# A change to a kernel

A Trainium2 kernel in raw Bass. Each change is traced through the code before it is run; then its result is given, and at the end why.

## The inputs

The reference program's inputs, by name, type and shape:

~~~text
x: float32 [2048, 256]
adj: int32 [2048, 2048]
L0_gnn_in_W: float32 [256, 256]
L0_gnn_in_b: float32 [256]
L0_gnn_out_W: float32 [256, 256]
L0_gnn_out_b: float32 [256]
L0_gnn_r_W: float32 [256, 768]
L0_gnn_r_b: float32 [256]
L0_gnn_z_W: float32 [256, 768]
L0_gnn_z_b: float32 [256]
L0_gnn_h_W: float32 [256, 768]
L0_gnn_h_b: float32 [256]
L0_gnn_o1_W: float32 [256, 256]
L0_gnn_o1_b: float32 [256]
L0_gnn_o2_W: float32 [256, 256]
L0_gnn_o2_b: float32 [256]
L1_gnn_w_self: float32 [256, 256]
L1_gnn_w_neigh: float32 [256, 256]
~~~

## The kernel

This version passes the check below. Parts that the changes do not touch are left out, as marked.

~~~python
from contextlib import ExitStack
import concourse.bass as bass
from concourse import mybir
ALU = mybir.AluOpType
ACT = mybir.ActivationFunctionType
AX = mybir.AxisListType
F32 = mybir.dt.float32
F16 = mybir.dt.float16
I32 = mybir.dt.int32
P = 128
N = 2048
D = 256
STEPS = 5
TILES = N // P
CHUNK = 512
CHUNKS = N // CHUNK
PER_CHUNK = CHUNK // P
FT = D // P
KT = 3 * FT
UNITS = 3 * FT
R, Z, H = 0, 1, 2
HI, LO = 0, 1
EPS = 1e-5
STATE_SCALE = 2.0 ** 11
TH_SCALE = 2.0 ** 15
EXP_MASK = 0x7F800000
MANT = 2.0 ** 23
RSQRT_GUESS = 0x5F3759DF
def gnn_kernel(nc, x, adj, in_W, in_b, out_W, out_b, r_W, r_b, z_W, z_b, h_W, h_b,
               o1_W, o1_b, o2_W, o2_b, w_self, w_neigh, out):
    ctx = ExitStack()
    with ctx:
        ctx.enter_context(nc.allow_non_contiguous_dma(reason="biases as columns, 256 numbers each"))
        def sb(name, shape, dt):
            return ctx.enter_context(nc.sbuf_tensor(name, shape, dt))
        def sem(name):
            return ctx.enter_context(nc.semaphore(name))
# ... lines 38 to 45 left out
        ident = sb("ident", [P, P], F32)
# ... lines 47 to 74 left out
        DB = D + 1
# ... lines 76 to 82 left out
        head_n = late[:, 12288:14336].rearrange("p (w g d) -> p w g d", w=4, g=FT)
# ... lines 84 to 86 left out
        wsum_all = late[:, 16128:16384]
# ... lines 88 to 97 left out
        psum = ctx.enter_context(nc.psum_tensor("psum", [P, 8, CHUNK], F32))
        bank = [psum[:, i, :] for i in range(8)]
# ... lines 100 to 141 left out
        state_new = sem("state_new")
# ... lines 143 to 148 left out
        ones_ready = sem("ones_ready")
# ... lines 150 to 152 left out
        head_scaled = sem("head_scaled")
        head_turned = sem("head_turned")
# ... lines 155 to 160 left out
        th_split = sem("th_split")
        norm_ready = sem("norm_ready")
        h2t_hi = sem("h2t_hi")
        h2t_split = sem("h2t_split")
        wsum_summed = sem("wsum_summed")
        wsum_ready = sem("wsum_ready")
        th_summed = sem("th_summed")
        th_ready = sem("th_ready")
        o2_summed = sem("o2_summed")
        o2_taken = sem("o2_taken")
        h2_ready = sem("h2_ready")
        h2_turned = sem("h2_turned")
# ... lines 173 to 179 left out
        N_WEIGHT_DMAS = 3 + 2 + 2
        DEG_SPLIT = 1152
        def chunk_of(c):
            return slice(c * CHUNK, (c + 1) * CHUNK)
        def adj_moving(g, jt, c):
            if g < FT:
                return AT16[:, PER_CHUNK * c:PER_CHUNK * (c + 1), jt, :]
            return A16[:, jt, chunk_of(c)]
        def uv_slot(c, g):
            return c % 2 if g == 0 else g + 1
        GROUPS = [(Z, 0, 4), (Z, 1, 5), (R, 0, 6), (R, 1, 7), (H, 0, 4), (H, 1, 5)]
        G = len(GROUPS)
        UV = 2 * FT
        TH_BANKS = [(0, 1), (2, 3)]
        OUT_BANKS = [6, 7, 4, 5]
        H2_BANKS = [(0, 1), (2, 4), (5, 0), (1, 2)]
        TURNS = [(0, 1), (2, 3), (0, 1), (6, 7)]
        DEG_BANKS = [6, 7, 6, 7, 4, 5, 6, 7]
        X_SLOT = [0, 0, 1, 1]
        X_BANKS = [0, 6, 2, 0]
        TURN_AT, COMBINE_AT, SCALE_AT, BACK_AT, LOW_AT = 1, 2, 3, 4, 5
        def unit_at(slot, stage):
            return [slot - stage] if 0 <= slot - stage < UNITS else []
        DEG_SLOTS = {9: 0, 10: 1, 13: 2}
        PRODUCTS = {s: [(2, range(s - 1, s))] for s in range(4, TILES)}
        PRODUCTS[3] = [(2, range(0, 3))]
        for s, piece in enumerate([(0, range(0, 4)), (0, range(4, 8)), (0, range(8, 12)), (0, range(12, TILES)),
                                   (3, range(0, 8)), (1, range(0, 4)), (1, range(4, 8))], 7):
            PRODUCTS[s].append(piece)
        CAST_IN = {s: [s + 1] for s in range(5)}
        CAST_IN[5] = [6, 7]
        CAST_IN.update({s: [s + 2] for s in range(6, TILES - 2)})
        PRODUCTS_LEFT = [(1, range(8, TILES)), (2, [TILES - 1]), (3, range(8, TILES))]
        block = ctx.enter_context(nc.Block())
        @block.sync
        def _(sp):
            for c in range(CHUNKS):
                sp.dma_start(xs[:, 4 * c:4 * c + 4, :],
                             x[chunk_of(c), :].rearrange("(t p) d -> p t d", p=P)).then_inc(x_loaded[c], 16)
            def load_gate_weights():
                for q, src in enumerate((r_W, z_W, h_W)):
                    sp.dma_start(wst[:, 2 * q:2 * q + 2, :],
                                 src.rearrange("(m p) k -> p m k", p=P)).then_inc(weights_loaded, 16)
                for s, (src, b) in enumerate(((in_W, in_b), (out_W, out_b))):
                    sp.dma_start(inw[:, s, :, 0:D],
                                 src.rearrange("(k p) d -> p k d", p=P)).then_inc(weights_loaded, 16)
                    sp.dma_start(inw[:, s, :, D:DB],
                                 b.rearrange("(k p a) -> p k a", p=P, a=1)).then_inc(weights_loaded, 16)
            for it in range(TILES):
                if it >= 2:
                    sp.wait_ge(adj_cast, it - 1)
                sp.dma_start(a_in[:, it % 2, :], adj[it * P:(it + 1) * P, :]).then_inc(adj_loaded[it % 2], 16)
                if it == 0:
                    load_gate_weights()
                if it == 3:
                    for q, src in enumerate((r_b, z_b, h_b)):
                        sp.dma_start(gate_b[:, 2 * q:2 * q + 2],
                                     src.rearrange("(m p) -> p m", p=P)).then_inc(biases_loaded, 16)
                    sp.dma_start(o1b[:, :], o1_b.rearrange("(m p) -> p m", p=P)).then_inc(biases_loaded, 16)
            sp.wait_ge(uv_summed, STEPS * CHUNKS * UV)
            for w, src in enumerate((o1_W, o2_W, w_self, w_neigh)):
                sp.dma_start(head_n[:, w, :, :], src.rearrange("(g p) d -> p g d", p=P)).then_inc(head_loaded, 16)
            sp.dma_start(o2b_all, o2_b.rearrange("(a d) -> a d", a=1).broadcast_to([P, D])).then_inc(head_loaded, 16)
            for c in range(CHUNKS):
                sp.dma_start(xr[:, 4 * c:4 * c + 4, :],
                             x[chunk_of(c), :].rearrange("(t p) d -> p t d", p=P)).then_inc(xr_loaded, 16)
            for b in range(2 * CHUNKS):
                sp.wait_ge(out_ready, b + 1)
                sp.dma_start(out[2 * b * P:(2 * b + 2) * P, :].rearrange("(t p) d -> p t d", p=P),
                             x1[:, 2 * b:2 * b + 2, :]).then_inc(stored, 16)
            sp.wait_ge(stored, 16 * 2 * CHUNKS)
        @block.gpsimd
        def _(pool):
            nc.gpsimd.memset(ident[:, :], 0.0).then_inc(ident_zeroed, 1)
            nc.gpsimd.memset(ones16[:, :], 1.0)
            pool.wait_ge(ident_zeroed, 1)
            nc.gpsimd.affine_select(out=ident[:, :], in_=ident[:, :], compare_op=ALU.not_equal, fill=1.0,
                                    base=0, pattern=[[-1, P]], channel_multiplier=1).then_inc(ident_ready, 1)
            pool.wait_ge(ident_ready, 1)
            nc.gpsimd.tensor_copy(ident16[:, :], ident[:, :]).then_inc(ident16_ready, 1)
            left = slice(0, DEG_SPLIT)
            nc.gpsimd.memset(deg_out[:, left], 0.0).then_inc(deg_added, 1)
            for it in range(TILES):
                for c in range(CHUNKS):
                    if X_SLOT[c] == it:
                        pool.wait_ge(h0_ready, c + 1)
                        rows = slice(4 * c, 4 * c + 4)
                        nc.gpsimd.tensor_scalar(state_n[:, HI, rows, :], xs[:, rows, :], STATE_SCALE, None,
                                                ALU.mult).then_inc(h0_hi, 1)
                pool.wait_ge(adj_cast, it + 1)
                pool.wait_ge(deg_added, it + 1)
                nc.gpsimd.tensor_tensor(deg_out[:, left], deg_out[:, left], A16[:, it, left],
                                        ALU.add).then_inc(deg_added, 1)
            pool.wait_ge(uv_summed, STEPS * CHUNKS * UV)
            pool.wait_ge(uv_used, STEPS * CHUNKS - 1)
            nc.gpsimd.memset(ones32, 1.0).then_inc(ones_ready, 1)
            pool.wait_ge(head_loaded, 16 * 5)
            pool.wait_ge(xr_loaded, 16 * CHUNKS)
            for t in range(TILES):
                nc.gpsimd.tensor_tensor(xr[:, t, :], xr[:, t, :], o2b_all, ALU.add).then_inc(xb_ready, 1)
        @block.scalar
        def _(act):
            def cast(it):
                act.wait_ge(adj_loaded[it % 2], 16 * (it // 2 + 1))
                if it == TILES - 4:
                    act.wait_ge(x_turned, CHUNKS)
                    act.wait_ge(node_split, 2 * CHUNKS)
                nc.scalar.activation(A16[:, it, :], a_in[:, it % 2, :], ACT.Copy,
                                     accum_out=deg_col[:, it:it + 1]).then_inc(adj_cast, 1)
            cast(0)
            for it in range(TILES):
                for c in range(CHUNKS):
                    if X_SLOT[c] == it:
                        b = X_BANKS[c]
                        act.wait_ge(x_turned, c + 1)
                        nc.scalar.activation(state_t[:, :, chunk_of(c)], psum[:, b:b + 2, :],
                                             ACT.Copy).then_inc(state_new, FT)
                for ahead in CAST_IN.get(it, ()):
                    cast(ahead)
                for u in unit_at(it, TURN_AT):
# ... lines 300 to 302 left out
                    nc.scalar.activation(wt[:, u % 2, :, :], bank[0].rearrange("p (k n) -> p k n", k=4),
                                         ACT.Copy).then_inc(wt_ready, 1)
                for u in unit_at(it, COMBINE_AT):
                    act.wait_ge(w_combined, u + 1)
                    nc.scalar.activation(wst[:, u, 0:2 * D].rearrange("p (i d) -> p i d", i=2), psum[:, 6:8, 0:D],
                                         ACT.Copy)
                    nc.scalar.activation(c_gate[:, u, :], psum[:, 6:8, D], ACT.Copy).then_inc(cw_ready, 1)
                for u in unit_at(it, BACK_AT):
                    q, m = divmod(u, FT)
# ... lines 312 to 315 left out
                    nc.scalar.activation(W16[:, HI, q, 4:6, cols],
                                         bank[3][:, 0:2 * P].rearrange("p (k n) -> p k n", n=P),
                                         ACT.Copy).then_inc(w_hi, 1)
                if it in DEG_SLOTS:
                    c = DEG_SLOTS[it]
                    act.wait_ge(deg_maxed, c + 1)
                    nc.scalar.activation(deg_in[:, chunk_of(c)], bank[DEG_BANKS[c]],
                                         ACT.Copy).then_inc(deg_ready, 1)
            for i in range(CHUNKS - 1, 2 * CHUNKS):
                act.wait_ge(deg_maxed, i + 1)
                dst = deg_in[:, chunk_of(i)] if i < CHUNKS else deg_out[:, chunk_of(i - CHUNKS)]
                nc.scalar.activation(dst, bank[DEG_BANKS[i]], ACT.Copy).then_inc(deg_ready, 1)
            def split_state(t, c):
                for f in range(FT):
                    act.wait_ge(state_new, t * (CHUNKS * FT) + FT * c + f + 1)
                    nc.scalar.activation(ss[:, HI, f, :], state_t[:, f, chunk_of(c)], ACT.Copy,
                                         scale=k_scale[:, 0:1]).then_inc(s_hi, 1)
            def split_uv(t, c, g):
                act.wait_ge(uv_summed, t * (CHUNKS * UV) + UV * c + g + 1)
                user = c - 1 if g == 0 else c
                if user >= 1:
                    act.wait_ge(uv_used, t * CHUNKS + user)
                nc.scalar.activation(uv[:, uv_slot(c, g), HI, :], bank[g], ACT.Copy,
                                     scale=u_scale[:, 0:1]).then_inc(uv_hi, 1)
            def split_nodes(t, c):
                for j, b in enumerate(TURNS[c]):
                    act.wait_ge(turned, t * (2 * CHUNKS) + 2 * c + j + 1)
                    nc.scalar.activation(state_n[:, HI, 4 * c + 2 * j:4 * c + 2 * j + 2, :],
                                         bank[b].rearrange("p (t d) -> p t d", d=D), ACT.Copy,
                                         scale=STATE_SCALE).then_inc(node_hi, 1)
            def switch_on(t, c, n):
                q, m, b = GROUPS[n]
                u = FT * q + m
                act.wait_ge(gate_biased, t * (CHUNKS * G) + G * c + n + 1)
                dst = zt[:, m, :] if q == Z else bank[b]
                nc.scalar.activation(dst, bank[b], ACT.Tanh if q == H else ACT.Sigmoid,
                                     bias=gate_b[:, u:u + 1], scale=inv[:, u:u + 1]).then_inc(gate_on, 1)
            def split_rs(t, c):
                act.wait_ge(gate_summed, t * (CHUNKS * G) + G * c + 4)
                for f in range(FT):
                    act.wait_ge(rs_ready, t * (CHUNKS * FT) + FT * c + f + 1)
                    nc.scalar.activation(ss[:, HI, f, :], bank[6 + f], ACT.Copy,
                                         scale=k_scale[:, 0:1]).then_inc(rs_hi, 1)
            def split_final(c):
                act.wait_ge(state_new, STEPS * CHUNKS * FT + FT * (c + 1))
                nc.scalar.activation(fin[:, c, HI, :, :], state_t[:, :, chunk_of(c)], ACT.Copy,
                                     scale=STATE_SCALE).then_inc(final_hi, 1)
            def turned_heads():
                act.wait_ge(head_scaled, 1)
                for w in range(3):
                    act.wait_ge(head_turned, w + 1)
                    nc.scalar.activation(head_t[:, HI, w, :, :], bank[w].rearrange("p (k d) -> p k d", k=FT),
                                         ACT.Copy, scale=head_scale[:, w:w + 1]).then_inc(head_hi, 1)
                act.wait_ge(head_turned, 4)
                act.wait_ge(uv_used, STEPS * CHUNKS)
                nc.scalar.activation(neigh_t, bank[3].rearrange("p (k d) -> p k d", k=FT),
                                     ACT.Copy).then_inc(neigh_ready, 1)
            def hidden_on(c):
                for g, b in enumerate(TH_BANKS[c % 2]):
                    act.wait_ge(th_summed, FT * c + g + 1)
                    nc.scalar.activation(bank[b], bank[b], ACT.Tanh, bias=o1b[:, g:g + 1],
                                         scale=head_inv[:, 0:1]).then_inc(th_ready, 1)
                for g, b in enumerate(TH_BANKS[c % 2]):
                    act.wait_ge(th_ready, FT * c + g + 1)
                    nc.scalar.activation(th[:, HI, g, chunk_of(c)], bank[b], ACT.Copy,
                                         scale=TH_SCALE).then_inc(th_hi, 1)
            def step(t, final):
                for c in range(CHUNKS):
                    last = c == CHUNKS - 1
                    if not last:
                        split_uv(t, c + 1, 0)
                    for n in range(4):
                        switch_on(t, c, n)
                        if last and n < 3:
                            split_final(n) if final else split_nodes(t, n)
                    split_rs(t, c)
                    if not last:
                        split_uv(t, c + 1, 1)
                    elif final:
                        turned_heads()
                        hidden_on(0)
                    switch_on(t, c, 4)
                    switch_on(t, c, 5)
                    if not last:
                        split_state(t, c + 1)
                        split_uv(t, c + 1, 2)
                        split_uv(t, c + 1, 3)
                if not final:
                    split_state(t + 1, 0)
                    split_nodes(t, CHUNKS - 1)
                    for g in range(UV):
                        split_uv(t + 1, 0, g)
            act.wait_ge(u_scale_ready, 1)
            for g in range(UV):
                split_uv(0, 0, g)
            act.wait_ge(scales_ready, 1)
            act.wait_ge(biases_loaded, 16 * 4)
            split_state(0, 0)
            with act.Fori(0, STEPS - 1) as t:
                step(t, False)
            step(STEPS - 1, True)
            split_final(CHUNKS - 1)
            for c in range(1, CHUNKS):
                hidden_on(c)
            act.wait_ge(wsum_summed, 1)
            nc.scalar.activation(wsum_all, bank[3][:, 0:D], ACT.Copy).then_inc(wsum_ready, 1)
            def normalise(c):
                act.wait_ge(norm_ready, c // 2 + 1)
                for j in range(4 * c, 4 * c + 4):
                    ins = nc.scalar.activation(h2[:, j, :], x1[:, j, :], ACT.Relu, bias=shift[:, j:j + 1],
                                               scale=rstd[:, j:j + 1])
                ins.then_inc(h2_ready, 1)
            def turned_h2(c):
                for f, b in enumerate(H2_BANKS[c]):
                    act.wait_ge(h2_turned, FT * c + f + 1)
                    nc.scalar.activation(h2t[:, HI, f, chunk_of(c)], bank[b], ACT.Copy,
                                         scale=STATE_SCALE).then_inc(h2t_hi, 1)
            def park(c):
                act.wait_ge(h2col_ready, c + 1)
                for b in range(2 * c, 2 * c + 2):
                    act.wait_ge(self_summed, b + 1)
                    nc.scalar.activation(h2[:, 2 * b:2 * b + 2, :],
                                         bank[OUT_BANKS[b % 4]].rearrange("p (t d) -> p t d", d=D),
                                         ACT.Copy, scale=head_inv[:, 2:3]).then_inc(self_parked, 1)
            normalise(0)
            normalise(1)
            turned_h2(0)
            turned_h2(1)
            normalise(2)
            normalise(3)
            park(0)
            turned_h2(2)
            turned_h2(3)
            for c in range(1, CHUNKS):
                park(c)
        @block.vector
        def _(dve):
            chain = [0]
            def link(ins):
                chain[0] += 1
                ins.then_inc(dve_chain, 1)
                dve.wait_ge(dve_chain, chain[0])
            def inverse_root(sl):
# ... lines 459 to 469 left out
            def power_of_two(dst, src, exponent):
                link(nc.vector.tensor_scalar(dst.bitcast(I32), src.bitcast(I32), EXP_MASK, None, ALU.bitwise_and))
                link(nc.vector.tensor_scalar(dst.bitcast(I32), dst.bitcast(I32), -1.0, (exponent + 254) * MANT,
                                             ALU.mult, ALU.add))
# ... lines 474 to 555 left out
            def split_final(c):
                dve.wait_ge(final_hi, c + 1)
                nc.vector.scalar_tensor_tensor(fin[:, c, LO, :, :], state_t[:, :, chunk_of(c)], STATE_SCALE,
                                               fin[:, c, HI, :, :], ALU.mult, ALU.subtract).then_inc(final_split, 1)
            def max_heads():
                dve.wait_ge(head_loaded, 16 * 5)
                nc.vector.tensor_reduce(head_max, head_n[:, 0:3, :, :].rearrange("p w g d -> p w (g d)"), AX.X,
                                        ALU.max, apply_absolute_value=True).then_inc(head_maxed, 1)
            def scale_heads():
                dve.wait_ge(head_max_summed, 1)
                link(nc.vector.tensor_scalar(head_max, bank[3][:, 0:3], 2.0 ** -100, None, ALU.max))
                power_of_two(head_scale, head_max, 14)
                link(nc.vector.reciprocal(head_inv, head_scale))
                nc.vector.tensor_scalar(head_inv[:, 1:2], head_inv[:, 1:2], 1.0 / TH_SCALE, None, ALU.mult)
                nc.vector.tensor_scalar(head_inv[:, 2:3], head_inv[:, 2:3], 1.0 / STATE_SCALE, None, ALU.mult)
                nc.vector.tensor_scalar(head_inv[:, 0:1], head_inv[:, 0:1], 1.0 / STATE_SCALE, None,
                                        ALU.mult).then_inc(head_scaled, 1)
            def split_heads():
                for w in range(3):
                    dve.wait_ge(head_hi, w + 1)
                    nc.vector.scalar_tensor_tensor(head_t[:, LO, w, :, :], bank[w].rearrange("p (k d) -> p k d", k=FT),
                                                   head_scale[:, w:w + 1], head_t[:, HI, w, :, :],
                                                   ALU.mult, ALU.subtract).then_inc(head_split, 1)
            def split_hidden(c):
                for g, b in enumerate(TH_BANKS[c % 2]):
                    dve.wait_ge(th_hi, FT * c + g + 1)
                    nc.vector.scalar_tensor_tensor(th[:, LO, g, chunk_of(c)], bank[b], TH_SCALE,
                                                   th[:, HI, g, chunk_of(c)],
                                                   ALU.mult, ALU.subtract).then_inc(th_split, 1)
            LINKS = CHUNKS * (G + 2 * FT)
            links = [0]
            def step_link(t, ins):
                links[0] += 1
                ins.then_inc(step_chain, 1)
                dve.wait_ge(step_chain, t * LINKS + links[0])
            def split_state(t, c):
                for f in range(FT):
                    dve.wait_ge(s_hi, t * (CHUNKS * FT) + FT * c + f + 1)
                    nc.vector.scalar_tensor_tensor(ss[:, LO, f, :], state_t[:, f, chunk_of(c)],
                                                   k_scale[:, 0:1], ss[:, HI, f, :],
                                                   ALU.mult, ALU.subtract).then_inc(s_split, 1)
            def split_uv(t, c, g):
                dve.wait_ge(uv_hi, t * (CHUNKS * UV) + UV * c + g + 1)
                slot = uv_slot(c, g)
                nc.vector.scalar_tensor_tensor(uv[:, slot, LO, :], bank[g], u_scale[:, 0:1],
                                               uv[:, slot, HI, :], ALU.mult, ALU.subtract).then_inc(uv_split, 1)
            def split_nodes(t, c):
                for j, b in enumerate(TURNS[c]):
                    dve.wait_ge(node_hi, t * (2 * CHUNKS) + 2 * c + j + 1)
                    rows = slice(4 * c + 2 * j, 4 * c + 2 * j + 2)
                    nc.vector.scalar_tensor_tensor(state_n[:, LO, rows, :],
                                                   bank[b].rearrange("p (t d) -> p t d", d=D),
                                                   STATE_SCALE, state_n[:, HI, rows, :],
                                                   ALU.mult, ALU.subtract).then_inc(node_split, 1)
            def add_degrees(t, c, n):
                q, m, b = GROUPS[n]
                u = FT * q + m
                dve.wait_ge(gate_summed, t * (CHUNKS * G) + G * c + n + 1)
                step_link(t, nc.vector.scalar_tensor_tensor(bank[b], deg_in[:, chunk_of(c)],
                                                            c_gate[:, u, 0:1], bank[b], ALU.mult, ALU.add))
                nc.vector.scalar_tensor_tensor(bank[b], deg_out[:, chunk_of(c)], c_gate[:, u, 1:2],
                                               bank[b], ALU.mult, ALU.add).then_inc(gate_biased, 1)
            def reset_state(t, c, f):
                dve.wait_ge(gate_on, t * (CHUNKS * G) + G * c + 2 + f + 1)
                nc.vector.tensor_tensor(bank[6 + f], bank[6 + f], state_t[:, f, chunk_of(c)],
                                        ALU.mult).then_inc(rs_ready, 1)
            def split_rs(t, c):
                for f in range(FT):
                    dve.wait_ge(rs_hi, t * (CHUNKS * FT) + FT * c + f + 1)
                    nc.vector.scalar_tensor_tensor(ss[:, LO, f, :], bank[6 + f], k_scale[:, 0:1],
                                                   ss[:, HI, f, :], ALU.mult, ALU.subtract).then_inc(rs_split, 1)
            def update(t, c, f):
                dve.wait_ge(gate_on, t * (CHUNKS * G) + G * c + 4 + f + 1)
                h = bank[4 + f]
                st = state_t[:, f, chunk_of(c)]
                step_link(t, nc.vector.tensor_tensor(h, h, st, ALU.subtract))
                step_link(t, nc.vector.tensor_tensor(h, h, zt[:, f, :], ALU.mult))
                nc.vector.tensor_tensor(st, h, st, ALU.add).then_inc(state_new, 1)
            def step(t, final):
                links[0] = 0
                for c in range(CHUNKS):
                    last = c == CHUNKS - 1
                    if not last:
                        split_uv(t, c + 1, 0)
                    for n in range(4):
                        add_degrees(t, c, n)
                        if n >= 2:
                            reset_state(t, c, n - 2)
                        if last and n < 3:
                            split_final(n) if final else split_nodes(t, n)
                        if last and n == 2 and final:
                            max_heads()
                    split_rs(t, c)
                    if not last:
                        split_uv(t, c + 1, 1)
                    elif final:
                        scale_heads()
                        split_heads()
                        split_hidden(0)
                    add_degrees(t, c, 4)
                    add_degrees(t, c, 5)
                    update(t, c, 0)
                    update(t, c, 1)
                    if not last:
                        split_state(t, c + 1)
                        split_uv(t, c + 1, 2)
                        split_uv(t, c + 1, 3)
                if not final:
                    split_state(t + 1, 0)
                    split_nodes(t, CHUNKS - 1)
                    for g in range(UV):
                        split_uv(t + 1, 0, g)
# ... lines 668 to 670 left out
            split_state(0, 0)
            with dve.Fori(0, STEPS - 1) as t:
                step(t, False)
            step(STEPS - 1, True)
            def first_layer(c):
                for j in range(2):
                    b = 2 * c + j
                    dve.wait_ge(xb_ready, 2 * b + 2)
                    dve.wait_ge(o2_summed, b + 1)
                    rows = slice(2 * b, 2 * b + 2)
                    ins = nc.vector.scalar_tensor_tensor(x1[:, rows, :],
                                                         bank[OUT_BANKS[b % 4]].rearrange("p (t d) -> p t d", d=D),
                                                         head_inv[:, 1:2], xr[:, rows, :], ALU.mult, ALU.add)
                    ins.then_inc(o2_taken, 1)
                dve.wait_ge(o2_taken, 2 * c + 2)
                for j in range(4):
                    ins = nc.vector.bn_stats(stats[:, j, :], x1[:, 4 * c + j, :])
                link(ins)
                for j in range(4):
                    ins = nc.vector.bn_aggr(mv[:, 4 * c + j, :], stats[:, j, :])
                link(ins)
            def norms(pair):
                sl = slice(8 * pair, 8 * pair + 8)
                inverse_root(sl)
                nc.vector.scalar_tensor_tensor(shift[:, sl], mv[:, sl, 0], -1.0, rstd[:, sl],
                                               ALU.mult, ALU.mult).then_inc(norm_ready, 1)
            def split_column(c):
                sl = slice(4 * c, 4 * c + 4)
                dve.wait_ge(h2_ready, c + 1)
                link(nc.vector.tensor_scalar(h2col[:, sl, 0], h2[:, sl, 0], STATE_SCALE, None, ALU.mult))
                nc.vector.scalar_tensor_tensor(h2col[:, sl, 1], h2[:, sl, 0], STATE_SCALE, h2col[:, sl, 0],
                                               ALU.mult, ALU.subtract).then_inc(h2col_ready, 1)
            def split_h2(c):
                for f, b in enumerate(H2_BANKS[c]):
                    dve.wait_ge(h2t_hi, FT * c + f + 1)
                    nc.vector.scalar_tensor_tensor(h2t[:, LO, f, chunk_of(c)], bank[b], STATE_SCALE,
                                                   h2t[:, HI, f, chunk_of(c)],
                                                   ALU.mult, ALU.subtract).then_inc(h2t_split, 1)
            split_final(CHUNKS - 1)
            split_hidden(1)
            first_layer(0)
            split_hidden(2)
            first_layer(1)
            split_hidden(3)
            norms(0)
            split_column(0)
            split_column(1)
            first_layer(2)
            first_layer(3)
            norms(1)
            split_h2(0)
            split_h2(1)
            split_column(2)
            split_column(3)
            split_h2(2)
            split_h2(3)
            dve.wait_ge(s_summed, 1)
            link(nc.vector.tensor_reduce(s_col[:, :], bank[3][:, 0:2 * TILES].rearrange("p (t s) -> p t s", s=2),
                                         AX.X, ALU.add))
            link(nc.vector.tensor_scalar(deg_col[:, :], deg_col[:, :], 0.0, 1.0 / STATE_SCALE, ALU.is_gt, ALU.mult))
            link(nc.vector.tensor_tensor(s_col[:, :], s_col[:, :], deg_col[:, :], ALU.mult))
            dve.wait_ge(wsum_ready, 1)
            flat = "p t d -> p (t d)"
            for b in range(2 * CHUNKS):
                dve.wait_ge(self_parked, b + 1)
                for n in (2 * b, 2 * b + 1):
                    ins = nc.vector.scalar_tensor_tensor(h2[:, n, :], wsum_all, s_col[:, n:n + 1], h2[:, n, :],
                                                         ALU.mult, ALU.add)
                link(ins)
                rows = slice(2 * b, 2 * b + 2)
                nc.vector.scalar_tensor_tensor(x1[:, rows, :].rearrange(flat), h2[:, rows, :].rearrange(flat), 0.0,
                                               x1[:, rows, :].rearrange(flat), ALU.max, ALU.add).then_inc(out_ready, 1)
        @block.tensor
        def _(pe):
            mm = nc.tensor.matmul
            def sum_group(c, g, tiles):
                f = g % FT
# ... lines 748 to 754 left out
            for it in range(TILES):
# ... lines 756 to 764 left out
                for c in range(CHUNKS):
                    if X_SLOT[c] == it:
                        pe.wait_ge(h0_ready, c + 1)
                        if c == 3:
                            pe.wait_ge(state_new, FT)
                        for f in range(FT):
                            for j in range(4):
# ... lines 772 to 774 left out
                for u in unit_at(it, TURN_AT):
                    if u == 0:
                        pe.wait_ge(weights_loaded, 16 * N_WEIGHT_DMAS)
                        pe.wait_ge(state_new, FT * CHUNKS)
                    else:
                        pe.wait_ge(wt_ready, u)
# ... lines 781 to 830 left out
            def whole_group(t, c, g):
                pe.wait_ge(uv_split, t * (CHUNKS * UV) + UV * (c - 1) + g + 1)
                sum_group(c, g, range(TILES))
            def gate_terms(t, c, n, kts, first, final):
                q, m, b = GROUPS[n]
                for i, k in enumerate(kts):
# ... lines 837 to 844 left out
            def gates_rz(t, c, n):
                if n < 2:
                    pe.wait_ge(state_new, (t + 1) * (CHUNKS * FT) + FT * c + n - 1)
                if n == 0:
                    pe.wait_ge(s_split, t * (CHUNKS * FT) + FT * (c + 1))
                gate_terms(t, c, n, (4, 5, 0, 1, 2, 3), True, True).then_inc(gate_summed, 1)
            def gates_h_uv(t, c):
                for n in (4, 5):
                    pe.wait_ge(gate_on, t * (CHUNKS * G) + G * c + n - 3)
                    last = gate_terms(t, c, n, (0, 1, 2, 3), True, False)
                last.then_inc(uv_used, 1)
            def gates_h_rs(t, c):
                for n in (4, 5):
                    for f in range(FT):
                        pe.wait_ge(rs_split, t * (CHUNKS * FT) + FT * c + f + 1)
                        last = gate_terms(t, c, n, (UV + f,), False, f == FT - 1)
                    last.then_inc(gate_summed, 1)
            def turn(t, c):
                pe.wait_ge(state_new, (t + 1) * (CHUNKS * FT) + FT * (c + 1))
                for j, b in enumerate(TURNS[c]):
                    for k in range(2):
                        for f in range(FT):
                            jt = 4 * c + 2 * j + k
                            last = nc.tensor.transpose(bank[b][:, k * D + f * P:k * D + (f + 1) * P],
                                                       state_t[:, f, jt * P:(jt + 1) * P], ident[:, :])
                    last.then_inc(turned, 1)
            def turn_heads():
                pe.wait_ge(uv_split, STEPS * CHUNKS * UV)
                pe.wait_ge(head_loaded, 16 * 5)
                pe.wait_ge(head_maxed, 1)
                pe.wait_ge(ones_ready, 1)
                mm(bank[3][:, 0:3], ones32, head_max, start=True, stop=True).then_inc(head_max_summed, 1)
                for w in range(4):
                    if w == 3:
                        pe.wait_ge(head_scaled, 1)
                    for k in range(FT):
                        for g in range(FT):
                            last = nc.tensor.transpose(bank[w][:, k * D + g * P:k * D + (g + 1) * P],
                                                       head_n[:, w, g, k * P:(k + 1) * P], ident[:, :])
                    last.then_inc(head_turned, 1)
            def three_passes(dst, w, k, x):
                for j, (wp, xp) in enumerate(((HI, HI), (HI, LO), (LO, HI))):
                    last = mm(dst, x[xp], head_t[:, wp, w, k, :],
                              start=(k == 0 and j == 0), stop=(k == FT - 1 and j == 2))
                return last
            def first_layer_hidden(c):
                pe.wait_ge(head_split, 2 if c == 0 else 3)
                if c == 1:
                    pe.wait_ge(neigh_ready, 1)
                pe.wait_ge(final_split, c + 1)
                if c >= 2:
                    pe.wait_ge(th_split, FT * (c - 1))
                for g, b in enumerate(TH_BANKS[c % 2]):
                    for k in range(FT):
                        for j, (wp, xp) in enumerate(((HI, HI), (LO, HI), (HI, LO))):
                            last = mm(bank[b], head_t[:, wp, 0, k, g * P:(g + 1) * P], fin[:, c, xp, k, :],
                                      start=(k == 0 and j == 0), stop=(k == FT - 1 and j == 2))
                    last.then_inc(th_summed, 1)
            def step(t, final):
                for c in range(CHUNKS):
                    last_chunk = c == CHUNKS - 1
                    if not last_chunk:
                        whole_group(t, c + 1, 0)
                    for n in range(4):
                        gates_rz(t, c, n)
                        if last_chunk and n < 3 and not final:
                            if n == 0:
                                pe.wait_ge(uv_split, t * (CHUNKS * UV) + UV * c + 2)
                            elif n == 1:
                                pe.wait_ge(uv_split, t * (CHUNKS * UV) + UV * c + 4)
                            else:
                                pe.wait_ge(node_split, (t + 1) * (2 * CHUNKS) + 2)
                            turn(t, n)
                    if last_chunk and final:
                        turn_heads()
                    gates_h_uv(t, c)
                    if not last_chunk:
                        whole_group(t, c + 1, 1)
                    elif final:
                        first_layer_hidden(0)
                    gates_h_rs(t, c)
                    if not last_chunk:
                        whole_group(t, c + 1, 2)
                        whole_group(t, c + 1, 3)
                if not final:
                    pe.wait_ge(node_split, (t + 1) * (2 * CHUNKS) + 2 * (CHUNKS - 1))
                    for g in range(UV):
                        if g == UV - 1:
                            turn(t, CHUNKS - 1)
                        sum_group(0, g, range(0, TILES - 4))
                    pe.wait_ge(node_split, (t + 2) * (2 * CHUNKS))
                    for g in range(UV):
                        sum_group(0, g, range(TILES - 4, TILES))
            with pe.Fori(0, STEPS - 1) as t:
                step(t, False)
            step(STEPS - 1, True)
            def first_layer_out(c):
                pe.wait_ge(th_split, FT * (c + 1))
                for j in range(2):
                    b = 2 * c + j
                    if b == 2:
                        pe.wait_ge(state_new, (STEPS + 1) * (CHUNKS * FT))
                    if b >= 4:
                        pe.wait_ge(o2_taken, b - 3)
                    for i in range(2):
                        n = 2 * b + i
                        for k in range(FT):
                            last = three_passes(bank[OUT_BANKS[b % 4]][:, i * D:(i + 1) * D], 1, k,
                                                [th[:, h, k, n * P:(n + 1) * P] for h in (HI, LO)])
                    last.then_inc(o2_summed, 1)
            def turn_h2(c):
                pe.wait_ge(h2_ready, c + 1)
                for f, b in enumerate(H2_BANKS[c]):
                    if b in OUT_BANKS:
                        pe.wait_ge(o2_taken, OUT_BANKS.index(b) + 5)
                    elif c >= 2:
                        pe.wait_ge(h2t_split, c)
                    for j in range(4):
                        last = nc.tensor.transpose(bank[b][:, j * P:(j + 1) * P],
                                                   h2[:, 4 * c + j, f * P:(f + 1) * P], ident[:, :])
                    last.then_inc(h2_turned, 1)
            def sum_neighbours(c):
                pe.wait_ge(h2col_ready, c + 1)
                for jt in range(4 * c, 4 * c + 4):
                    for it in range(TILES):
                        last = mm(bank[3][:, 2 * it:2 * it + 2], AT16[:, it, jt, :], h2col[:, jt, :],
                                  start=(jt == 0 and it == 0), stop=(jt == TILES - 1), skip_group_check=True)
                if c == CHUNKS - 1:
                    last.then_inc(s_summed, 1)
            def own_term(c):
                pe.wait_ge(h2t_split, FT * (c + 1))
                if c == 1:
                    pe.wait_ge(h2t_split, 5)
                for j in range(2):
                    b = 2 * c + j
                    if b < 4:
                        pe.wait_ge(o2_taken, 4 + b + 1)
                    else:
                        pe.wait_ge(self_parked, b - 3)
                    for i in range(2):
                        n = 2 * b + i
                        for k in range(FT):
                            last = three_passes(bank[OUT_BANKS[b % 4]][:, i * D:(i + 1) * D], 2, k,
                                                [h2t[:, h, k, n * P:(n + 1) * P] for h in (HI, LO)])
                    last.then_inc(self_summed, 1)
            first_layer_hidden(1)
            first_layer_out(0)
            first_layer_hidden(2)
            first_layer_out(1)
            first_layer_hidden(3)
            first_layer_out(2)
            pe.wait_ge(th_split, FT * CHUNKS)
            pe.wait_ge(ones_ready, 1)
            for k in range(FT):
                last = mm(bank[3][:, 0:D], ones32, neigh_t[:, k, :], start=(k == 0), stop=(k == FT - 1))
            last.then_inc(wsum_summed, 1)
            first_layer_out(3)
            turn_h2(0)
            pe.wait_ge(wsum_ready, 1)
            sum_neighbours(0)
            turn_h2(1)
            sum_neighbours(1)
            own_term(0)
            turn_h2(2)
            sum_neighbours(2)
            turn_h2(3)
            sum_neighbours(3)
            for c in range(1, CHUNKS):
                own_term(c)
_INS = ['x', 'adj', 'L0_gnn_in_W', 'L0_gnn_in_b', 'L0_gnn_out_W', 'L0_gnn_out_b', 'L0_gnn_r_W', 'L0_gnn_r_b',
        'L0_gnn_z_W', 'L0_gnn_z_b', 'L0_gnn_h_W', 'L0_gnn_h_b', 'L0_gnn_o1_W', 'L0_gnn_o1_b', 'L0_gnn_o2_W',
        'L0_gnn_o2_b', 'L1_gnn_w_self', 'L1_gnn_w_neigh']
def kernel(**inputs):
    import numpy as np
    import concourse.bacc as bacc
    from concourse.bass_utils import run_bass_kernel_spmd
    nc = bacc.Bacc("TRN2", target_bir_lowering=False, num_devices=1)
    arrays, args = {}, []
    for name in _INS:
        a = np.ascontiguousarray(inputs[name])
        arrays[name + "_dram"] = a
        args.append(nc.dram_tensor(name + "_dram", a.shape, mybir.dt.from_np(a.dtype), kind="ExternalInput").ap())
    out = nc.dram_tensor("out_dram", (N, D), F32, kind="ExternalOutput").ap()
# ... lines 1028 to 1031 left out
~~~

## The check

Each version is built for the chip and then run in the instruction-level simulator with its race detector on. The run must end, and the outputs must be finite and agree with the reference within bounds. A version can fail by a data race, a semaphore race, a deadlock, NaN or inf, wrong values, a read of memory that it has not written, or a refusal by the build. The simulator fills memory that was never written with NaN and refuses most reads of bytes that still belong to an earlier tile. The race detector takes semaphore waits and drains, with what follows from them, as order. Queue order serves between TensorE's matmuls and transposes, except in the row-tile case below; on another engine it does not order a compute instruction's write after an earlier compute instruction's read, whatever the distance. It also counts as data races, when nothing orders them, two engines on one PSUM bank and 32-partition quadrant, reads included; two matmuls from different row tiles of one tiling mode into one bank and quadrant; and two Pool instructions in which different Q7 cores both read or both write the same 16 partitions, the cores being counted from each operand's start partition. A wait on an engine's compute instruction covers its earlier compute instructions. Most reads of SBUF or PSUM bytes last written under another tensor's name are refused, padding included.

## Change 1, to the kernel above

~~~diff
--- before.py
+++ after.py
@@ -190,8 +190,9 @@
         GROUPS = [(Z, 0, 4), (Z, 1, 5), (R, 0, 6), (R, 1, 7), (H, 0, 4), (H, 1, 5)]
         G = len(GROUPS)
         UV = 2 * FT
-        TH_BANKS = [(0, 1), (2, 3)]
-        OUT_BANKS = [6, 7, 4, 5]
+        TH_BANKS = [(0, 1), (2, 3), (4, 5), (0, 1)]
+        OUT_BANKS = [6, 7, 2, 3, 4, 5, 6, 7]
+        OWN_BANKS = [6, 7, 4, 5]
         H2_BANKS = [(0, 1), (2, 4), (5, 0), (1, 2)]
         TURNS = [(0, 1), (2, 3), (0, 1), (6, 7)]
         DEG_BANKS = [6, 7, 6, 7, 4, 5, 6, 7]
@@ -371,11 +372,11 @@
                 nc.scalar.activation(neigh_t, bank[3].rearrange("p (k d) -> p k d", k=FT),
                                      ACT.Copy).then_inc(neigh_ready, 1)
             def hidden_on(c):
-                for g, b in enumerate(TH_BANKS[c % 2]):
+                for g, b in enumerate(TH_BANKS[c]):
                     act.wait_ge(th_summed, FT * c + g + 1)
                     nc.scalar.activation(bank[b], bank[b], ACT.Tanh, bias=o1b[:, g:g + 1],
                                          scale=head_inv[:, 0:1]).then_inc(th_ready, 1)
-                for g, b in enumerate(TH_BANKS[c % 2]):
+                for g, b in enumerate(TH_BANKS[c]):
                     act.wait_ge(th_ready, FT * c + g + 1)
                     nc.scalar.activation(th[:, HI, g, chunk_of(c)], bank[b], ACT.Copy,
                                          scale=TH_SCALE).then_inc(th_hi, 1)
@@ -393,7 +394,6 @@
                         split_uv(t, c + 1, 1)
                     elif final:
                         turned_heads()
-                        hidden_on(0)
                     switch_on(t, c, 4)
                     switch_on(t, c, 5)
                     if not last:
@@ -414,9 +414,11 @@
             with act.Fori(0, STEPS - 1) as t:
                 step(t, False)
             step(STEPS - 1, True)
+            hidden_on(0)
+            hidden_on(1)
             split_final(CHUNKS - 1)
-            for c in range(1, CHUNKS):
-                hidden_on(c)
+            hidden_on(2)
+            hidden_on(3)
             act.wait_ge(wsum_summed, 1)
             nc.scalar.activation(wsum_all, bank[3][:, 0:D], ACT.Copy).then_inc(wsum_ready, 1)
             def normalise(c):
@@ -435,7 +437,7 @@
                 for b in range(2 * c, 2 * c + 2):
                     act.wait_ge(self_summed, b + 1)
                     nc.scalar.activation(h2[:, 2 * b:2 * b + 2, :],
-                                         bank[OUT_BANKS[b % 4]].rearrange("p (t d) -> p t d", d=D),
+                                         bank[OWN_BANKS[b % 4]].rearrange("p (t d) -> p t d", d=D),
                                          ACT.Copy, scale=head_inv[:, 2:3]).then_inc(self_parked, 1)
             normalise(0)
             normalise(1)
@@ -443,10 +445,9 @@
             turned_h2(1)
             normalise(2)
             normalise(3)
-            park(0)
             turned_h2(2)
             turned_h2(3)
-            for c in range(1, CHUNKS):
+            for c in range(CHUNKS):
                 park(c)
         @block.vector
         def _(dve):
@@ -577,7 +578,7 @@
                                                    head_scale[:, w:w + 1], head_t[:, HI, w, :, :],
                                                    ALU.mult, ALU.subtract).then_inc(head_split, 1)
             def split_hidden(c):
-                for g, b in enumerate(TH_BANKS[c % 2]):
+                for g, b in enumerate(TH_BANKS[c]):
                     dve.wait_ge(th_hi, FT * c + g + 1)
                     nc.vector.scalar_tensor_tensor(th[:, LO, g, chunk_of(c)], bank[b], TH_SCALE,
                                                    th[:, HI, g, chunk_of(c)],
@@ -651,7 +652,6 @@
                     elif final:
                         scale_heads()
                         split_heads()
-                        split_hidden(0)
                     add_degrees(t, c, 4)
                     add_degrees(t, c, 5)
                     update(t, c, 0)
@@ -679,7 +679,7 @@
                     dve.wait_ge(o2_summed, b + 1)
                     rows = slice(2 * b, 2 * b + 2)
                     ins = nc.vector.scalar_tensor_tensor(x1[:, rows, :],
-                                                         bank[OUT_BANKS[b % 4]].rearrange("p (t d) -> p t d", d=D),
+                                                         bank[OUT_BANKS[b]].rearrange("p (t d) -> p t d", d=D),
                                                          head_inv[:, 1:2], xr[:, rows, :], ALU.mult, ALU.add)
                     ins.then_inc(o2_taken, 1)
                 dve.wait_ge(o2_taken, 2 * c + 2)
@@ -706,17 +706,18 @@
                     nc.vector.scalar_tensor_tensor(h2t[:, LO, f, chunk_of(c)], bank[b], STATE_SCALE,
                                                    h2t[:, HI, f, chunk_of(c)],
                                                    ALU.mult, ALU.subtract).then_inc(h2t_split, 1)
+            split_hidden(0)
+            split_hidden(1)
             split_final(CHUNKS - 1)
-            split_hidden(1)
             first_layer(0)
             split_hidden(2)
             first_layer(1)
             split_hidden(3)
             norms(0)
+            first_layer(2)
             split_column(0)
+            first_layer(3)
             split_column(1)
-            first_layer(2)
-            first_layer(3)
             norms(1)
             split_h2(0)
             split_h2(1)
@@ -874,14 +875,14 @@
                 pe.wait_ge(head_maxed, 1)
                 pe.wait_ge(ones_ready, 1)
                 mm(bank[3][:, 0:3], ones32, head_max, start=True, stop=True).then_inc(head_max_summed, 1)
-                for w in range(4):
-                    if w == 3:
-                        pe.wait_ge(head_scaled, 1)
-                    for k in range(FT):
-                        for g in range(FT):
-                            last = nc.tensor.transpose(bank[w][:, k * D + g * P:k * D + (g + 1) * P],
-                                                       head_n[:, w, g, k * P:(k + 1) * P], ident[:, :])
-                    last.then_inc(head_turned, 1)
+                for w in range(3):
+                    turn_head(w)
+            def turn_head(w):
+                for k in range(FT):
+                    for g in range(FT):
+                        last = nc.tensor.transpose(bank[w][:, k * D + g * P:k * D + (g + 1) * P],
+                                                   head_n[:, w, g, k * P:(k + 1) * P], ident[:, :])
+                last.then_inc(head_turned, 1)
             def three_passes(dst, w, k, x):
                 for j, (wp, xp) in enumerate(((HI, HI), (HI, LO), (LO, HI))):
                     last = mm(dst, x[xp], head_t[:, wp, w, k, :],
@@ -892,9 +893,11 @@
                 if c == 1:
                     pe.wait_ge(neigh_ready, 1)
                 pe.wait_ge(final_split, c + 1)
-                if c >= 2:
-                    pe.wait_ge(th_split, FT * (c - 1))
-                for g, b in enumerate(TH_BANKS[c % 2]):
+                if c == 2:
+                    pe.wait_ge(state_new, (STEPS + 1) * (CHUNKS * FT))
+                if c == 3:
+                    pe.wait_ge(th_split, FT)
+                for g, b in enumerate(TH_BANKS[c]):
                     for k in range(FT):
                         for j, (wp, xp) in enumerate(((HI, HI), (LO, HI), (HI, LO))):
                             last = mm(bank[b], head_t[:, wp, 0, k, g * P:(g + 1) * P], fin[:, c, xp, k, :],
@@ -915,13 +918,11 @@
                             else:
                                 pe.wait_ge(node_split, (t + 1) * (2 * CHUNKS) + 2)
                             turn(t, n)
-                    if last_chunk and final:
-                        turn_heads()
                     gates_h_uv(t, c)
                     if not last_chunk:
                         whole_group(t, c + 1, 1)
                     elif final:
-                        first_layer_hidden(0)
+                        turn_heads()
                     gates_h_rs(t, c)
                     if not last_chunk:
                         whole_group(t, c + 1, 2)
@@ -942,23 +943,21 @@
                 pe.wait_ge(th_split, FT * (c + 1))
                 for j in range(2):
                     b = 2 * c + j
-                    if b == 2:
-                        pe.wait_ge(state_new, (STEPS + 1) * (CHUNKS * FT))
-                    if b >= 4:
-                        pe.wait_ge(o2_taken, b - 3)
+                    if b >= 6:
+                        pe.wait_ge(o2_taken, b - 5)
                     for i in range(2):
                         n = 2 * b + i
                         for k in range(FT):
-                            last = three_passes(bank[OUT_BANKS[b % 4]][:, i * D:(i + 1) * D], 1, k,
+                            last = three_passes(bank[OUT_BANKS[b]][:, i * D:(i + 1) * D], 1, k,
                                                 [th[:, h, k, n * P:(n + 1) * P] for h in (HI, LO)])
                     last.then_inc(o2_summed, 1)
             def turn_h2(c):
                 pe.wait_ge(h2_ready, c + 1)
                 for f, b in enumerate(H2_BANKS[c]):
-                    if b in OUT_BANKS:
-                        pe.wait_ge(o2_taken, OUT_BANKS.index(b) + 5)
+                    if c < 3 and b in OUT_BANKS:
+                        pe.wait_ge(o2_taken, OUT_BANKS.index(b) + 1)
                     elif c >= 2:
-                        pe.wait_ge(h2t_split, c)
+                        pe.wait_ge(h2t_split, FT * (c - 2) + f)
                     for j in range(4):
                         last = nc.tensor.transpose(bank[b][:, j * P:(j + 1) * P],
                                                    h2[:, 4 * c + j, f * P:(f + 1) * P], ident[:, :])
@@ -977,39 +976,39 @@
                     pe.wait_ge(h2t_split, 5)
                 for j in range(2):
                     b = 2 * c + j
-                    if b < 4:
-                        pe.wait_ge(o2_taken, 4 + b + 1)
-                    else:
+                    if b < 2:
+                        pe.wait_ge(o2_taken, 6 + b + 1)
+                    elif b >= 4:
                         pe.wait_ge(self_parked, b - 3)
                     for i in range(2):
                         n = 2 * b + i
                         for k in range(FT):
-                            last = three_passes(bank[OUT_BANKS[b % 4]][:, i * D:(i + 1) * D], 2, k,
+                            last = three_passes(bank[OWN_BANKS[b % 4]][:, i * D:(i + 1) * D], 2, k,
                                                 [h2t[:, h, k, n * P:(n + 1) * P] for h in (HI, LO)])
                     last.then_inc(self_summed, 1)
+            pe.wait_ge(head_scaled, 1)
+            turn_head(3)
+            first_layer_hidden(0)
             first_layer_hidden(1)
+            first_layer_hidden(2)
             first_layer_out(0)
-            first_layer_hidden(2)
             first_layer_out(1)
             first_layer_hidden(3)
             first_layer_out(2)
-            pe.wait_ge(th_split, FT * CHUNKS)
-            pe.wait_ge(ones_ready, 1)
+            first_layer_out(3)
+            turn_h2(0)
+            pe.wait_ge(o2_taken, 4)
             for k in range(FT):
                 last = mm(bank[3][:, 0:D], ones32, neigh_t[:, k, :], start=(k == 0), stop=(k == FT - 1))
             last.then_inc(wsum_summed, 1)
-            first_layer_out(3)
-            turn_h2(0)
+            turn_h2(1)
             pe.wait_ge(wsum_ready, 1)
-            sum_neighbours(0)
-            turn_h2(1)
-            sum_neighbours(1)
-            own_term(0)
-            turn_h2(2)
-            sum_neighbours(2)
-            turn_h2(3)
-            sum_neighbours(3)
-            for c in range(1, CHUNKS):
+            for c in range(2):
+                sum_neighbours(c)
+            for c in range(2, CHUNKS):
+                turn_h2(c)
+                sum_neighbours(c)
+            for c in range(CHUNKS):
                 own_term(c)
 _INS = ['x', 'adj', 'L0_gnn_in_W', 'L0_gnn_in_b', 'L0_gnn_out_W', 'L0_gnn_out_b', 'L0_gnn_r_W', 'L0_gnn_r_b',
         'L0_gnn_z_W', 'L0_gnn_z_b', 'L0_gnn_h_W', 'L0_gnn_h_b', 'L0_gnn_o1_W', 'L0_gnn_o1_b', 'L0_gnn_o2_W',
~~~

### Trace

1. The hunks, in order.
 - Constants: `TH_BANKS` gets four pairs, (0,1), (2,3), (4,5), (0,1). `OUT_BANKS` gets eight entries, 6,7,2,3,4,5,6,7. `OWN_BANKS` = 6,7,4,5 is new.
 - ACT: `hidden_on` indexes `TH_BANKS[c]`. `hidden_on(0)` leaves the final step. The tail becomes hidden 0, hidden 1, `split_final(3)`, hidden 2, hidden 3. `park` reads `OWN_BANKS`, and all parks come last.
 - DVE: `split_hidden(0)` leaves the step. `first_layer` reads `OUT_BANKS[b]`. `first_layer(2)` and `first_layer(3)` interleave with the `split_column` calls.
 - PE: `turn_heads` turns w = 0..2 after `gates_h_uv`. `turn_head(3)` comes after the step, behind `head_scaled`. The waits of `first_layer_hidden`, `first_layer_out`, `turn_h2` and `own_term` change. In the tail, the wsum product moves from before `first_layer_out(3)` to after `turn_h2(0)`.

2. Head transposes. `turn_heads` waits `uv_split >= STEPS * CHUNKS * UV` = 80, so the last DVE reads of banks 0..3 are done. The `ones32` product goes to bank 3, and DVE reads it in `scale_heads`, whose last instruction increments `head_scaled`. PE waits `head_scaled >= 1` before `turn_head(3)` overwrites bank 3, which closes that reuse. `turn_head` is defined below `turn_heads` but is bound before the first call.

3. Can ACT stick in `turned_heads`, which wants `head_turned >= 4` before `switch_on(t, c, 4)`? PE reaches `turn_head(3)` after `gates_h_rs(t, 3)`. That needs `rs_split`, which ACT and DVE feed in `split_rs`, ahead of `turned_heads` on ACT and of `scale_heads` and `split_heads` on DVE. It does not need `gate_on` for n = 4 or 5. `ones_ready` needs `uv_used >= 19`, reached at chunk 2 of the last step. Head turn 4 is therefore reached, `neigh_ready` follows, and ACT goes on. No cycle here.

4. Hidden layer banks.
 - c = 0: banks 0,1 behind `head_split >= 2`, DVE's last reads of head banks 0 and 1.
 - c = 1: banks 2,3 behind `head_split >= 3` and `neigh_ready`, the readers of banks 2 and 3.
 - c = 2: banks 4,5 behind `state_new >= (STEPS + 1) * 8` = 48. The start gives 4 chunks times 2 = 8 and five steps give 40, so 48 is the last `update`, after its reads of banks 4 and 5.
 - c = 3: banks 0,1 behind `th_split >= 2`, that is `split_hidden(0)` complete.
 All four are ordered.

5. Does the new order of hidden and out run? `first_layer_hidden(2)` needs `final_split >= 3`, given inside the final step. `first_layer_out(0)` needs `th_split >= 2`. ACT runs `hidden_on(0)` at its tail start and DVE runs `split_hidden(0)`, so that arrives. `first_layer_out(1)` needs 4, from `split_hidden(1)`. `first_layer_hidden(3)` needs `final_split >= 4`; ACT does `split_final(3)` after hidden 1 and DVE after `split_hidden(1)`. DVE's `first_layer(0)` waits `o2_summed` 1 and 2, `first_layer(1)` waits 3 and 4, and PE issues all four before hidden 3. `split_hidden(3)` then gets its `th_hi`. No cycle.

6. Out banks. b = 0,1 use banks 6,7, last read by DVE in `split_rs`, and `th_split >= 2` covers that earlier DVE work. b = 2,3 use banks 2,3 behind `th_split >= 4`. b = 4,5 use banks 4,5 behind `th_split >= 6`. b = 6,7 use banks 6,7 behind `o2_taken >= 1` and `>= 2`, the readers of b = 0 and 1. Ordered.

7. The moved wsum product. Does every wait upstream of it still have a supplier? PE's tail after `first_layer_out(2)` is now `first_layer_out(3)`, `turn_h2(0)`, `pe.wait_ge(o2_taken, 4)`, the two matmuls into `bank[3][:, 0:D]`, then `last.then_inc(wsum_summed, 1)`.
 - `turn_h2(0)` opens with `pe.wait_ge(h2_ready, c + 1)`, so PE needs `h2_ready >= 1`.
 - The printed increment of `h2_ready` is ACT's, in `normalise(c)`: `ins.then_inc(h2_ready, 1)`.
 - ACT's tail, unchanged by the diff at this place, is `hidden_on(3)`, `act.wait_ge(wsum_summed, 1)`, the copy to `wsum_all`, and only then `normalise(0)`.
 - `wsum_summed` is incremented once, by the PE product behind `turn_h2(0)`.

8. Values at that point: `h2_ready` = 0 and `wsum_summed` = 0. PE stands at `h2_ready >= 1` and ACT at `wsum_summed >= 1`. Could the def placement let `normalise(0)` run first? Its call is textually after the wsum wait in the same scalar stream, so it cannot. Could an omitted line give the increment? The omitted ACT lines lie in the set-up loop, and those of PE and DVE before the steps or inside helpers. `h2_ready >= 1` stands for a tail event, and the kernel before had the wsum product ahead of `turn_h2(0)`, which let ACT pass. The diff removed exactly that order.

9. The other engines at the stop. DVE finishes `norms(0)` and `first_layer(2)`, then waits in `split_column(0)` on `h2_ready >= 1`. It never reaches `first_layer(3)`. SP waits on `out_ready`. Pool ends after the `xb_ready` additions. None of them can release ACT or PE.

10. Remaining places, briefly. `turn_h2(0)` writes banks 0,1. Neither is in `OUT_BANKS` and c < 2, so it has no bank wait; `first_layer_out(3)` already waited `th_split >= 8`, covering hidden 3's reads. `turn_h2(1)` uses `OUT_BANKS.index(2) + 1` = 3 and `index(4) + 1` = 5, the right readers. All of this but the bank 0,1 reuse lies beyond the stop.

11. Weighing. Everything ahead of the stop is ordered by printed waits, so no race is seen to come first. The two-way wait between PE (`h2_ready`) and ACT (`wsum_summed`) holds on every schedule. The forecast is a deadlock: the run never ends, with DVE and SP held behind the pair.

Verdict before the run: it deadlocks (chance of passing: 2 in 100).

### Result

The version deadlocked.

~~~text
DeadlockException: Deadlock detected!
simulate(): machine quiescent with 43 timeline(s) still parked — deadlock:
  core 0 I-108: parked on SemWait { wait: SyncWait { sync_type: semaphore, id: 182, ant_name: Some("out_ready"), wait_mode: sem_ge_imm, wait_value: Some(1), wait_reg: None }, receive_overhead_ns: 0 }
  core 0 I-1968: parked on SemWait { wait: SyncWait { sync_type: semaphore, id: 175, ant_name: Some("h2_ready"), wait_mode: sem_ge_imm, wait_value: Some(1), wait_reg: None }, receive_overhead_ns: 7 }
  core 0 I-4910: parked on SemWait { wait: SyncWait { sync_type: semaphore, id: 175, ant_name: Some("h2_ready"), wait_mode: sem_ge_imm, wait_value: Some(1), wait_reg: None }, receive_overhead_ns: 29 }
[cut]
~~~

## Trying a fix

Steps 7 to 9 found this fault. The message, cut after three waits, parks I-1968 and I-4910 on `h2_ready` >= 1 and I-108 on `out_ready` >= 1; ACT's matching wait on `wsum_summed` is not in the shown part. The misplaced line is `turn_h2(0)` ahead of the wsum product.

~~~diff
--- before.py
+++ after.py
@@ -997,9 +997,9 @@
             first_layer_out(2)
             first_layer_out(3)
-            turn_h2(0)
             pe.wait_ge(o2_taken, 4)
             for k in range(FT):
                 last = mm(bank[3][:, 0:D], ones32, neigh_t[:, k, :], start=(k == 0), stop=(k == FT - 1))
             last.then_inc(wsum_summed, 1)
+            turn_h2(0)
             turn_h2(1)
             pe.wait_ge(wsum_ready, 1)
~~~

The product now needs only `o2_taken >= 4`, given by `first_layer(1)` on DVE. ACT then passes `wsum_summed`, runs `normalise(0)` and releases `turn_h2(0)`. Bank 3 stays ordered by `o2_taken` and `wsum_ready`, and `h2` is still first written behind the product. No count changes. The remaining risk is a tail race that the deadlock hid, or a reuse in the left-out layout lines; the recounted bank waits after the stop all name the right readers. Chance of passing: 88 in 100.

The patched version passed the check.

The pass confirms that the mutual wait is gone and that no further race or deadlock showed in the simulator; the patched version was not run on a chip. The patch cures the fault and keeps the new bank plan. It gives up `turn_h2(0)` ahead of the wsum product, so those transposes again follow ACT's copy. Moving ACT's wait and copy behind `normalise(0)` would also break the cycle in the code: `normalise(0)` would then write `h2` ahead of the product, and whether `h2` shares bytes with what the product reads stands in left-out layout lines.

## Why change 1 failed

An order that one engine's queue imposes must not close a cycle with the waits of another engine's queue. Here the rule follows from the two in-order streams: ACT's copy of the product stands ahead of `normalise(0)`, so the product may not stand behind anything on PE that `normalise(0)` releases. The PE and ACT waits were there before the change; what protected them was that the product preceded `turn_h2(0)`.

A chip would hang as well (not run): the code's own waits form the cycle, and the Trainium skill's page on debugging hangs counts an unsatisfiable set of semaphore waits among the usual causes.

The trace in hindsight. Steps 7 and 8 decided it, and step 9 fits the message: DVE in `split_column(0)` and SP on `out_ready`.

Recounted: `uv_split` 4 + 4·16 + 12 = 80; `state_new` 8 + 40 = 48; `ones_ready` behind `uv_used` 19; `turn_h2(1)` behind `o2_taken` 3 and 5. One remark is false: step 10 excepts the bank 0,1 reuse from what lies beyond the stop, but the transposes of `turn_h2(0)` that make it come after its `h2_ready` wait, so they never run either. The verdict does not rest on it.

Step 8 placed the left-out lines by position and rested on their holding no `h2_ready` increment; the parked waits for value 1 settle that. The patched version keeps the bank orders of steps 2, 4, 6 and 10, and its pass supports them in the simulator.

To carry over. When a producer is moved later on one engine's queue, list the waits it now stands behind and check that no increment for them depends, directly or through other engines, on an instruction that stands after the consumer's wait for that producer.
